# A change to a kernel

A Trainium2 kernel in raw Bass. Each change is traced through the code before it is run; then its result is given, and at the end why.

## The inputs

From the reference program:

~~~python
kernel_name = 'mk_xattn_ffn_d1_seqx_r4_0aba3b'
~~~

The reference program's inputs, by name, type and shape:

~~~text
x: float32 [32, 128, 256]
ctx_1024: float32 [32, 128, 256]
L0_xattn_Wq: float32 [256, 256]
L0_xattn_bq: float32 [256]
L0_xattn_Wk: float32 [256, 256]
L0_xattn_bk: float32 [256]
L0_xattn_Wv: float32 [256, 256]
L0_xattn_bv: float32 [256]
L0_xattn_Wd: float32 [256, 256]
L0_xattn_bd: float32 [256]
L0_ffn_w_red: float32 [256, 16]
L0_ffn_wg: float32 [8, 16]
L0_ffn_W1: float32 [8, 256, 512]
L0_ffn_b1: float32 [8, 512]
L0_ffn_W2: float32 [8, 512, 256]
L0_ffn_b2: float32 [8, 256]
~~~

## The kernel

This version passes the check below. Parts that the changes do not touch are left out, as marked.

~~~python
import concourse.bass as bass
from concourse import mybir
from contextlib import ExitStack
P = 128
C = 256
NH = 16
HD = C // NH
NT = 32
NTOK = NT * P
NE = 8
HID = 512
NG = 16
KC = C // P
# ... lines 14 to 25 left out
NB = P // NH
NC_ = NB // 2
NG_ = NH
# ... lines 29 to 36 left out
R1 = 20
NH1 = R1 // 2
S1 = (R1 * P - NE * (P - 1)) // P + 1
S2 = NS - S1
# ... lines 41 to 44 left out
MIX_AT = NS - 3 - MIX
FAR = 64.0 * P
ROUND = 1.5 * 2.0 ** 23 * P
LAST = NT + 9
FIRST = NT + 2
HOLD = NT - CR
ROUTE = R1 + 7
SLOTS_AT = {t: (t - FIRST,) for t in range(FIRST, LAST + 1)}
NEXT = LAST + 1 - FIRST
MATRIX_AT = (21, 23, 25, 27, 27, 29, 29, 31, 31, 32, 32, 33, 33, 33, 34, 34)
# ... lines 55 to 61 stand in the diff
ROWS_FIRST = 2
DOUBLE = 3
TAKEN_BY_SCALAR = (6, 7, 8, 9, 10, 11)
SCORES_AT = NEXT + 1
# ... lines 66 to 73 stand in the diff
        "scaled score st0 va0 va1 ve rs oh cnt rv selr selp selk invmm texp idg ids ig isc yo yb "
        "oh_a cnt_a cnt_r rv_a selr_a selp_a selk_a invmm_a texp_a idg_a taken_a "
        "gat0 gat1 gat2 gat3 gat4 gat5 xg sca0 sca1 sca2 sca3 w1s w1a gT gsum rsc up hid htr second gtr gel down").split()
def live(t):
    return 0 <= t < NT
def slotted(s):
    return 0 <= s < NS
def mixed(s):
    return MIX_AT <= s < MIX_AT + MIX
def column(s):
    return s if s < MIX_AT else s + NS - MIX_AT - MIX if mixed(s) else s - MIX
def units(s):
    return [S1 + WHOLE + 2 * (s - MIX_AT) + h for h in range(2)] if mixed(s) else [column(s)]
def build(nc, x, xc, wkvT, wqT, wdT, Wd, bkvq, bd, bd_col, w_redT, wgT_in, wg, W1b, W2, b2, out):
    f32, bf16, i32 = mybir.dt.float32, mybir.dt.bfloat16, mybir.dt.int32
    ALU, ACT, AX = mybir.AluOpType, mybir.ActivationFunctionType, mybir.AxisListType.X
    qkv_scr = nc.dram_tensor("qkv_scr", [NT // 2, P, NH, 2, W3], f32, kind="Internal").ap()
    row_scr = nc.dram_tensor("row_scr", [NTOK, ROW], f32, kind="Internal").ap()
    es = ExitStack()
    with es:
        def sb(name, shape, dt=f32):
            return es.enter_context(nc.sbuf_tensor(name, shape, dt))
        S = {n: es.enter_context(nc.semaphore(n)) for n in SEMS}
# ... lines 97 to 108 left out
        mask4 = sb("mask4", [P, NC_])
# ... lines 110 to 112 left out
        io_e = sb("io_e", [P, NT, NE])
        io_m = sb("io_m", [P, NE, NT])
# ... lines 115 to 122 left out
        seg_a = sb("seg_a", [P, NE, R1])
# ... lines 124 to 127 left out
        qkv = [sb(f"qkv{k}", [P, NH, 2, W3]) for k in range(2)]
        ql = [sb(f"ql{k}", [P, NH, 2, W3]) for k in range(2)]
        pad = sb("pad", [P, 3, 4 * C])
        x0 = sb("x0", [P, 2 * NH * P])[:, :]
        kx = x0[:, 0:2 * NG_ * NC_ * HD].rearrange("p (k n) -> p k n", k=2)
        cp = [sb(f"cp{k}", [P, KC, P]) for k in range(2)]
        ax = sb("ax", [P, NG_ * NC_ * HD])
        a2 = [sb(f"a2{k}", [P, C]) for k in range(2)]
        mx = sb("mx", [P, NH])
        sm = sb("sm", [P, NH])
        rsm = sb("rsm", [P, NH])
        oT = sb("oT", [P, KC, P])
# ... lines 140 to 146 left out
        glog = sb("glog", [P, NT, NE])
# ... lines 148 to 150 left out
        bT, bQ, bKV, bO, bY, bA, bL, bX = (bank(n) for n in ("bT", "bQ", "bKV", "bO", "bY", "bA", "bL", "bX"))
        lg = bL[:, 0:C].rearrange("p (g j) -> p g j", g=NH)
# ... lines 153 to 169 left out
        oh = sb("oh", [P, NT, NE], bf16)
        idg = sb("idg", [P, NSP], i32)
        ids = sb("ids", [P, NSP], i32)
        texp = sb("texp", [P, S1 + UNITS], i32)
        ohe = oh[:, :, :].rearrange("p n e -> p e n")
        ohe_a = oh[:, 0:R1, :].rearrange("p n e -> p e n")
# ... lines 176 to 183 left out
        selk_a = [r0[:, 1536 + 320 * k:1856 + 320 * k].bitcast(bf16)[:, 0:3 * S1 * NH1]
                  .rearrange("p (w k n) -> p w k n", w=3, k=S1) for k in range(2)]
        key_a, top_a, inc_a, gtm_a = early(2176, R1, NE), early(2368, R1), early(2400, NE, R1), early(2592, NE, R1)
        pre_a = early(2176, NE, R1)
        full, finc, fexc, pinc, pexc = (early(2784 + 8 * k, NE) for k in range(5))
        exc_a, slot_a, lim_a = early(2824, NE, R1), early(3016, NE, R1), early(3208, NE, R1)
        pos_a, rnd_a = early(3400, R1), early(3432, R1)
        posr_a, posk_a = (early(3568 + 16 * k, 16).bitcast(bf16)[:, 0:R1] for k in range(2))
        tcmp_a, tsum_a, inv2_a = early(3600, S1, NE), early(3744, S1), early(3768, S1)
# ... lines 193 to 196 left out
        key, top, inc, gtm = late(0, NT - R1, NE), late(96, NT - R1), late(128, NE, NT), late(384, NE, NT)
        rest, texc, shift, over, rank, delta, unit = (late(640 + 8 * k, NE) for k in range(7))
        both, inc2 = late(2240, 2 * NE), late(2256, 2 * NE)
        til, odd, tinc, oinc = both[:, 0:NE], both[:, NE:2 * NE], inc2[:, 0:NE], inc2[:, NE:2 * NE]
        last8, far = late(2272, NE), late(2280, R1)
# ... lines 202 to 222 left out
        def spread(in_):
            return in_.unsqueeze(2).broadcast_to((P, NG_, NC_, HD))
        def quarter(t):
            return t.rearrange("p (g c i) -> p g c i", g=NG_, c=NC_)
        mask_k = mask4[:, :].unsqueeze(1).unsqueeze(3).broadcast_to((P, NG_, NC_, HD))
        def sync_setup(eng):
            eng.dma_start(wT[:, :, 2 * C:3 * C], wqT).then_inc(S["ld_wq"], 16)
            eng.dma_start(wT[:, :, 0:2 * C], wkvT).then_inc(S["ld_wkv"], 16)
            eng.dma_start(bqkv[:, :, :].rearrange("p k c -> p (k c)"), bkvq.broadcast_to((P, 3 * C))
                          ).then_inc(S["ld_b"], 16)
        def sync_setup_output(eng):
            eng.dma_start(wst, Wd.rearrange("(a p) c -> p a c", p=P)).then_inc(S["ld_wo"], 16)
            eng.dma_start(wD[:, :, 0:C], wdT).then_inc(S["ld_wd"], 16)
            eng.dma_start(bdb[:, 0:C], bd.rearrange("(o n) -> o n", o=1).broadcast_to((P, C))).then_inc(S["ld_bd"], 16)
# ... lines 237 to 260 left out
        def sync_row(eng, g):
            if live(g):
# ... lines 263 to 269 left out
        def sync_attention(eng):
            sync_inputs(eng)
            for t in range(LAST + 2):
                p = t // 2
                if live(t) and t % 2 == 1:
# ... lines 275 to 280 left out
                if live(t) and t % 2 == 1:
# ... lines 282 to 285 left out
                    for h in range(2):
                        eng.dma_start(ql[p % 2][64 * h:64 * (h + 1), :, :, :],
                                      qkv_scr[p].rearrange("(h c g) x w d -> h x c g (w d)", h=2, c=NC_)[h]
                                      ).then_inc(S[f"ld_q{p % 2}"], 16)
                if not live(t) or t % 2 == 0:
                    sync_matrices(eng, t)
                m = t - B2_IN
                if 0 <= m < B2_PARTS:
# ... lines 294 to 296 left out
                    eng.dma_start(b2b[:, m * h:(m + 1) * h], b2.rearrange("e c -> (e c)").rearrange("(o n) -> o n", o=1)
                                  [:, m * h:(m + 1) * h].broadcast_to((P, h))).then_inc(S["ld_b2"], 16)
# ... lines 299 to 313 left out
        def pool_constants(eng):
# ... lines 315 to 320 left out
            eng.affine_select(out=tri[:, :], in_=tri[:, :], compare_op=ALU.is_gt, fill=-1.0, base=0,
# ... lines 322 to 325 left out
            eng.iota(io_e[:, :, :], [[0, NT], [-1, NE]], base=NE, channel_multiplier=0,
                     allow_small_or_imprecise_dtypes=True)
            eng.iota(io_m[:, :, :], [[0, NE], [P, NT]], base=0, channel_multiplier=0,
# ... lines 329 to 340 left out
        def pool_context(eng, a):
            if live(a):
# ... lines 343 to 348 left out
                for k in range(KC):
                    i_ = eng.tensor_copy(cp[a % 2][:, k, :].rearrange("p (e c h g) -> p e c h g", e=2, c=NC_, h=2),
                                         xcT[:, a % XC, KC + k, :].rearrange("p (h c e g) -> p e c h g", e=2, c=NC_, h=2))
                i_.then_inc(S["cp"], 1)
        def pool_expand(eng, t, z):
# ... lines 354 to 356 left out
            if z > 1:
                eng.wait_ge(S["qk"], z - 1)
            if z == 1:
                eng.wait_ge(S["gx"], 1)
            if 0 <= t - ROUTE - 1 < len(PIECES):
                done, count = PIECES[t - ROUTE - 1]
                eng.wait_ge(S[done], count)
            eng.tensor_tensor(quarter(kx[:, z % 2, :]), spread(ql[z // 2 % 2][:, :, z % 2, 0:HD]), mask_k,
                              ALU.mult).then_inc(S["kx"], 1)
# ... lines 366 to 372 stand in the diff
                if not live(z):
                    pool_context(eng, t + 1)
                if live(n) or live(d):
                    if live(n):
                        eng.wait_ge(S["va0"], n + 1)
                    if live(d):
                        eng.wait_ge(S["va1"], d + 1)
                    eng.tensor_scalar(ve[:, :], va[:, 1:3], EPS, None, ALU.add).then_inc(S["ve"], 1)
                    eng.wait_ge(S["ve"], t + 2)
                    eng.tensor_tensor(cat[d % CR][:, RS:RX + 1], ve[:, :], half2[:, :], ALU.pow).then_inc(S["rs"], 1)
                if live(d):
                    eng.wait_ge(S["rs"], t + 2)
                    eng.tensor_scalar(cat[d % CR][:, NB_:NB_ + 1], cat[d % CR][:, EXT - 1:EXT],
# ... lines 386 to 392 stand in the diff
                    pool_ffn(eng, 0)
                if live(v):
                    if v == 0:
                        eng.wait_ge(S["ld_bd"], 16)
                        eng.wait_ge(S["gxs"], 1)
                    eng.wait_ge(S["qad"], v + 1)
                    eng.tensor_tensor(xt[:, v % XR, :], xt[:, v % XR, :], bdb[:, :], ALU.add).then_inc(S["xb"], 1)
                if live(w):
                    eng.wait_ge(S["gm"], w + 1)
                    eng.tensor_scalar(glog[:, w, :], cat[w % CR][:, C:C + NE], gm[:, :], None,
                                      ALU.add).then_inc(S["gsub"], 1)
# ... lines 404 to 406 left out
        def pool_ffn(eng, s):
            c = s - 4
            gathers = (s,) if s < DOUBLE else (s, s + 1) if s == DOUBLE else (s + 1,)
            if s + 1 != S1:
                for a in gathers:
                    pool_gather(eng, a)
            if slotted(c):
# ... lines 414 to 416 left out
                eng.tensor_copy(isc[k][:, :], (idg if c < S1 else ids)[:, column(c):column(c) + 1]).then_inc(S["isc"], 1)
# ... lines 418 to 423 left out
            if s + 1 == S1:
                pool_gather(eng, S1)
        def pool_gather(eng, a):
            if a == 0:
                eng.wait_ge(S["idg_a"], 1)
                for k in range(CR):
                    eng.wait_ge(S[f"st_r{k}"], len(range(k, R1, CR)) * 16)
            if a == S1:
# ... lines 432 to 435 left out
            if slotted(a):
# ... lines 437 to 444 left out
                eng.indirect_dma_start(gr[k], None, row_scr[0:R1 * P] if a < S1 else row_scr,
# ... lines 446 to 450 left out
        def vector_setup(eng):
            eng.memset(pad[:, :, :], 0.0).then_inc(S["pad0"], 1)
            eng.wait_ge(S["iotas"], 1)
            for wide, row, n in ((io_r, io_r1, P), (io_k, io_k1, NSP)):
                eng.tensor_copy(wide[:, :, :], row[:, :].unsqueeze(2).broadcast_to((P, n, NT // 2))
                                ).then_inc(S["wide"], 1)
            eng.wait_ge(S["ld_g"], 16)
            eng.tensor_tensor(wgs, wgb, wgb, ALU.mult).then_inc(S["gsq"], 1)
            eng.wait_ge(S["gsq"], 1)
            eng.tensor_reduce(nr2[:, :], wgs.rearrange("p (e g) -> p e g", e=NE), AX,
# ... lines 461 to 464 left out
            eng.tensor_tensor(wT[:, :, 2 * C:3 * C], wT[:, :, 2 * C:3 * C],
                              bX[:, 0:C].unsqueeze(1).broadcast_to((P, KC, C)), ALU.add).then_inc(S["wTq"], 1)
            eng.wait_ge(S["ld_gr"], 16)
            eng.tensor_reduce(wsum[:, :], wrT, AX, ALU.add, negate=True).then_inc(S["ctr0"], 1)
            eng.wait_ge(S["ctr0"], 1)
            eng.scalar_tensor_tensor(wrc[0:NG, :, :].rearrange("p a c -> p (a c)"), wsum[:, :].broadcast_to((NG, C)),
                                     1.0 / C, wrT, ALU.mult, ALU.add).then_inc(S["ctr"], 1)
            eng.wait_ge(S["ident"], 1)
            eng.tensor_reduce(mask4[:, :], ident[:, :].rearrange("p (x c) -> p c x", c=NC_), AX,
                              ALU.add).then_inc(S["mask4"], 1)
            eng.wait_ge(S["gpow"], 1)
            eng.wait_ge(S["gmm"], 1)
            eng.tensor_tensor(gate[:, :, 0:NE], bY[:, C:C + KC * NE].rearrange("p (a e) -> p a e", a=KC),
                              nri[:, :].unsqueeze(1).broadcast_to((P, KC, NE)), ALU.mult).then_inc(S["gate"], 1)
        def shared(s1):
            return s1 + 7 < STEADY
# ... lines 481 to 487 stand in the diff
            return sum(1 for s in range(s1 + 1) if blocks(s) > 0)
        def expand(eng, s1):
# ... lines 490 to 495 stand in the diff
                    eng.wait_ge(S["mask4"], 1)
                eng.tensor_tensor(quarter(ax[:, :])[:, :, b:, :],
                                  bA[:, 0:C].rearrange("p (g i) -> p g i", g=NG_).unsqueeze(2)
                                  .broadcast_to((P, NG_, NC_ - b, HD)),
                                  mask4[:, b:].unsqueeze(1).unsqueeze(3).broadcast_to((P, NG_, NC_ - b, HD)),
                                  ALU.mult).then_inc(S["axv"], 1)
        def normed(eng, s0):
            eng.wait_ge(S["exp"], s0 + 1)
            eng.tensor_reduce(sm[:, :].rearrange("p (r c) -> p r c", c=NC_),
                              pr.rearrange("p (r j c) -> p r c j", j=NH, c=NC_), AX, ALU.add).then_inc(S["sm"], 1)
# ... lines 506 to 510 left out
            eng.tensor_tensor(a2[s0 % 2][:, :].rearrange("p (r j c) -> p r j c", j=NH, c=NC_),
                              pr.rearrange("p (r j c) -> p r j c", j=NH, c=NC_),
                              rsm[:, :].rearrange("p (r c) -> p r c", c=NC_).unsqueeze(2)
                              .broadcast_to((P, NC_, NH, NC_)), ALU.mult).then_inc(S["norm"], 1)
# ... lines 515 to 536 left out
        def vector_q(eng, a):
            eng.wait_ge(S["qq"], a + 1)
            eng.wait_ge(S["rs"], a + 1)
            eng.scalar_tensor_tensor(record(a)[:, 1, :, :], bQ[:, 0:C].rearrange("p (x c) -> p x c", c=HD),
                                     cat[(a - 10) % CR][:, RX:RX + 1],
                                     bqkv[:, 2, :].rearrange("p (x c) -> p x c", c=HD), ALU.mult, ALU.add)
# ... lines 543 to 545 left out
        def vector_attention(eng):
            for t in range(LAST + 1):
# ... lines 548 to 557 left out
                    eng.wait_ge(S["gx"], 1)
                    eng.wait_ge(S["ld_bd"], 16)
                    eng.tensor_copy(bdb[:, C:EXT], bY[:, 304:304 + NL])
                    eng.tensor_copy(wD[:, :, C:EXT], bY[:, 320:320 + KC * NL].rearrange("p (a e) -> p a e", a=KC)
                                    ).then_inc(S["gxs"], 1)
                if live(s0):
                    eng.wait_ge(S["qk"], s0 + 1)
                    eng.tensor_reduce(mx[:, :], lg, AX, ALU.max).then_inc(S["mx"], 1)
                    eng.wait_ge(S["mx"], s0 + 1)
                    eng.tensor_tensor(lg, lg, mx[:, :].unsqueeze(2).broadcast_to((P, NH, NH)),
# ... lines 568 to 573 stand in the diff
                    eng.wait_ge(S["wd"], w + 1)
                    eng.wait_ge(S["xb"], w + 1)
                    if w >= CR:
                        eng.wait_ge(S[f"st_r{w % CR}"], w // CR * 16)
                    eng.tensor_tensor(cat[w % CR][:, 0:EXT], bY[:, 0:EXT], xt[:, w % XR, :],
                                      ALU.add).then_inc(S["x2"], 1)
                    eng.wait_ge(S["x2"], w + 1)
                    if w > 0:
                        eng.wait_ge(S["gsub"], w)
                    eng.tensor_reduce(gm[:, :], cat[w % CR][:, C:C + NE], AX, ALU.max,
# ... lines 584 to 597 stand in the diff
                    vector_early(eng, 1)
                if live(s0) and t >= STEADY:
                    normed(eng, s0)
                if t == NT + 8:
                    vector_late(eng, 0)
                for s in SLOTS_AT.get(t, ()):
                    if t > NT + 8:
                        vector_slot(eng, s)
                        continue
                    vector_weights(eng, s)
                    if live(s1 + 1) and t + 1 >= STEADY:
                        expand(eng, s1 + 1)
                    vector_turned(eng, s)
# ... lines 611 to 645 stand in the diff
                after(eng.tensor_tensor(lim_a, pinc.unsqueeze(2).broadcast_to((P, NE, R1)), slot_a, ALU.is_le))
                after(eng.scalar_tensor_tensor(slot_a, lim_a, FAR, slot_a, ALU.mult, ALU.add))
                after(eng.tensor_tensor(slot_a, slot_a, ohe_a, ALU.mult))
            if part == 4:
                after(eng.tensor_reduce(pos_a, slot_a.rearrange("p e n -> p n e"), AX, ALU.add))
# ... lines 651 to 656 stand in the diff
                eng.tensor_scalar(texp[:, 0:S1], tsum_a, float(NE - 1), None, ALU.min).then_inc(S["texp_a"], 1)
            if part in (5, 6):
                k = part - 5
                n = slice(k * NH1, (k + 1) * NH1)
                eng.tensor_tensor(selr_a[k], io_r[:, :, 0:NH1], posr_a[:, n].unsqueeze(1)
                                  .broadcast_to((P, P, NH1)), ALU.is_equal).then_inc(S["selr_a"], 1)
                after(eng.tensor_tensor(selk_a[k][:, 0, :, :], io_k[:, 0:S1, 0:NH1],
                                        posk_a[:, n].unsqueeze(1).broadcast_to((P, S1, NH1)), ALU.is_equal))
                eng.tensor_scalar(selk_a[k][:, 1, :, :], selk_a[k][:, 0, :, :], pid[:, :], None,
                                  ALU.mult).then_inc(S["selp_a"], 1)
# ... lines 667 to 674 stand in the diff
                after(eng.tensor_scalar(inv2_a, bKV[:, 0:S1], -float(P), None, ALU.add))
                eng.scalar_tensor_tensor(idg[:, 0:S1], bKV[:, S1:2 * S1], float(P), inv2_a, ALU.mult,
                                         ALU.add).then_inc(S["idg_a"], 1)
        def vector_late(eng, part):
            def after(i_):
                rv[0] += 1
                i_.then_inc(S["rv"], 1)
                eng.wait_ge(S["rv"], rv[0])
            if part == 0:
                eng.wait_ge(S["gsub"], NT)
                eng.wait_ge(S["pvo"], NT)
                eng.wait_ge(S["taken_a"], 1)
                after(eng.scalar_tensor_tensor(key, glog[:, R1:NT, :], 0.0, io_e[:, R1:NT, :], ALU.is_ge, ALU.mult))
                after(eng.tensor_reduce(top, key, AX, ALU.max))
                eng.tensor_scalar(far, pos_a, float(S1 * P), FAR, ALU.is_lt, ALU.mult)
                eng.tensor_tensor(oh[:, R1:NT, :], key, top.unsqueeze(2).broadcast_to((P, NT - R1, NE)),
                                  ALU.is_equal).then_inc(S["oh"], 1)
            if part == 1:
                eng.wait_ge(S["cnt"], 1)
                after(eng.tensor_tensor_scan(inc.rearrange("p e n -> p (e n)"),
                                             seg[:, :, :].rearrange("p e n -> p (e n)"),
                                             bA[:, 0:NT * NE], 0.0, ALU.mult, ALU.add))
                after(eng.tensor_tensor(rest, inc[:, :, NT - 1], taken[:, :], ALU.subtract))
                after(eng.scalar_tensor_tensor(gtm, rest.unsqueeze(2).broadcast_to((P, NE, NT)), -float(HALF),
                                               io_m[:, :, :], ALU.add, ALU.is_gt))
            if part == 2:
                after(eng.tensor_reduce(til, gtm, AX, ALU.add))
                after(eng.scalar_tensor_tensor(odd, til, float(P), rest, ALU.mult, ALU.is_lt))
                after(eng.tensor_tensor_scan(inc2, one8[:, :], both, 0.0, ALU.mult, ALU.add))
            if part == 3:
                after(eng.tensor_tensor(texc, tinc, til, ALU.subtract))
                eng.tensor_scalar(over, oinc, -2.0 * MIX, 0.0, ALU.add, ALU.max)
                after(eng.scalar_tensor_tensor(shift, texc, float(P), taken[:, :], ALU.mult, ALU.subtract))
                eng.tensor_tensor(rank, over, oinc, ALU.add)
                after(eng.tensor_tensor(exc, shift.unsqueeze(2).broadcast_to((P, NE, NT)), inc, ALU.add))
                eng.scalar_tensor_tensor(rank, tinc, 2.0, rank, ALU.mult, ALU.add)
                after(eng.tensor_tensor(slot, bY[:, 0:NT * NE].rearrange("p (e n) -> p e n", e=NE), exc, ALU.add))
            if part == 4:
                after(eng.scalar_tensor_tensor(lim, tinc.unsqueeze(2).broadcast_to((P, NE, NT)), float(P), slot,
                                               ALU.mult, ALU.is_le))
                after(eng.tensor_scalar(delta, rank, -float(HALF), float(S2 * P), ALU.mult, ALU.add))
            if part == 5:
                after(eng.tensor_tensor(lim, lim, delta.unsqueeze(2).broadcast_to((P, NE, NT)), ALU.mult))
                after(eng.tensor_tensor(slot, slot, lim, ALU.add))
            if part == 6:
                after(eng.tensor_tensor(slot, slot, ohe, ALU.mult))
            if part == 7:
                after(eng.tensor_reduce(pos, slot.rearrange("p e n -> p n e"), AX, ALU.add))
                after(eng.tensor_tensor(pos[:, 0:R1], pos[:, 0:R1], far, ALU.add))
                after(eng.tensor_scalar(rnd, pos, (1.0 - P) / 2, ROUND, ALU.add, ALU.add))
                after(eng.tensor_scalar(posk, rnd, ROUND, None, ALU.subtract))
                after(eng.tensor_tensor(posr, pos, posk, ALU.subtract))
            if part in (8, 10):
                k = (part - 8) // 2
                n = slice(k * NH2, (k + 1) * NH2)
                after(eng.tensor_tensor(selk[k][:, 0, :, :], io_k[:, 0:S2P, :],
                                        posk[:, n].unsqueeze(1).broadcast_to((P, S2P, NH2)), ALU.is_equal))
                eng.tensor_scalar(selk[k][:, 1, :, :], selk[k][:, 0, :, :], pid[:, :], None,
                                  ALU.mult).then_inc(S["selp"], 1)
                eng.tensor_tensor(selk[k][:, 2, :, :], selk[k][:, 0, :, :],
                                  io_n[:, n].unsqueeze(1).broadcast_to((P, S2P, NH2)),
                                  ALU.mult).then_inc(S["selk"], 1)
            if part in (9, 11):
                k = (part - 9) // 2
                n = slice(k * NH2, (k + 1) * NH2)
                eng.tensor_tensor(selr[k], io_r[:, :, :], posr[:, n].unsqueeze(1).broadcast_to((P, P, NH2)),
                                  ALU.is_equal).then_inc(S["selr"], 1)
            if part == 12:
                eng.wait_ge(S["invmm"], 1)
                after(eng.tensor_scalar(inv2, bO[:, 0:S2], -float(P), None, ALU.add))
                after(eng.scalar_tensor_tensor(inv, bO[:, S2P:S2P + S2], float(P), inv2, ALU.mult, ALU.add))
                eng.tensor_scalar(idg[:, S1:NS], inv, 0.0, None, ALU.max).then_inc(S["idg"], 1)
                after(eng.tensor_scalar(emp, bO[:, S2P:S2P + S2], 0.0, float(NTOK + P), ALU.is_equal, ALU.mult))
                eng.tensor_tensor(ids[:, S1:NS], emp, inv, ALU.add).then_inc(S["ids"], 1)
            if part == 13:
                eng.scalar_tensor_tensor(unit, tinc, float(P), delta, ALU.mult, ALU.add)
                eng.tensor_tensor(last8, io_e[:, 0, :], odd, ALU.mult)
                after(eng.scalar_tensor_tensor(tcmp, tinc.unsqueeze(1).broadcast_to((P, UNITS, NE)), float(P),
                                               io_u[:, :].unsqueeze(2).broadcast_to((P, UNITS, NE)),
                                               ALU.mult, ALU.is_le))
                after(eng.tensor_tensor(here, unit.unsqueeze(1).broadcast_to((P, UNITS, NE)),
                                        io_u[:, :].unsqueeze(2).broadcast_to((P, UNITS, NE)), ALU.is_equal))
                after(eng.tensor_tensor(here, here, last8.unsqueeze(1).broadcast_to((P, UNITS, NE)), ALU.mult))
                after(eng.tensor_tensor(tcmp, tcmp, here, ALU.subtract))
                after(eng.tensor_reduce(tsum, tcmp, AX, ALU.add))
                eng.tensor_scalar(texp[:, S1:S1 + UNITS], tsum, float(NE - 1), None, ALU.min).then_inc(S["texp"], 1)
        def vector_slot(eng, s):
            vector_weights(eng, s)
            for part in LATE_UP.get(s, ()):
                vector_late(eng, part)
            vector_turned(eng, s)
            vector_hidden(eng, s)
            for part in LATE_TURNED.get(s, ()):
                vector_late(eng, part)
# ... lines 769 to 771 left out
        def vector_weights(eng, s):
            n = s - 1
            if n == 0:
                eng.wait_ge(S["texp_a"], 1)
                eng.wait_ge(S["ld_w1"], 16 * NE)
            if n == S1:
                eng.wait_ge(S["texp"], 1)
            if slotted(n):
# ... lines 780 to 785 left out
                eng.tensor_scalar(w1s[n % 2], w1f[:, bass.ds(ex * W1W, W1W)], 1.0, None,
                                  ALU.mult).then_inc(S["w1s"], 1)
# ... lines 788 to 800 left out
        def vector_down(eng, s):
# ... lines 802 to 804 left out
            if slotted(b):
                k = b % YR
                eng.tensor_reduce(gsum[b % 2], gr[b % RB][:, C:C + NE], AX, ALU.add).then_inc(S["gsum"], 1)
# ... lines 808 to 810 left out
                for h, eb in enumerate(held_v[b]):
                    n = slice(HALF * h, HALF * (h + 1)) if mixed(b) else slice(0, P)
# ... lines 813 to 818 left out
                eng.scalar_tensor_tensor(yo[k], yb[b % 2], rsc[b % 2], gr[b % RB][:, 0:C],
                                         ALU.mult, ALU.add).then_inc(S["yo"], 1)
# ... lines 821 to 824 left out
        def scalar_attention(eng):
            eng.dma_start(wgb, wg.rearrange("e g -> (e g)").rearrange("(o n) -> o n", o=1)
                          .broadcast_to((P, NE * NG))).then_inc(S["ld_g"], 16)
            eng.dma_start(xcT[:, 0, :, :], xc[0][:, 0, :, :]).then_inc(S["ld_cc"], 16)
            eng.dma_start(xt[:, 0, 0:C], x[0][:, 0, :]).then_inc(S["ld_xx"], 16)
            eng.dma_start(wrT, w_redT).then_inc(S["ld_gr"], 16)
            with nc.allow_non_contiguous_dma("wg transposed, 128 elements"):
                eng.dma_start(wgT[:, :], wgT_in).then_inc(S["ld_gt"], 16)
            eng.wait_ge(S["filled"], 2)
            eng.activation(warm[:, 0:1], half[:, :], ACT.Exp)
            eng.dma_start(xcT[:, 1, :, :], xc[0][:, 1, :, :]).then_inc(S["ld_c0"], 16)
# ... lines 836 to 844 stand in the diff
                    if s0 > 0:
                        eng.wait_ge(S["norm"], s0)
# ... lines 847 to 855 stand in the diff
                        scalar_ffn(eng, s)
                for s in SLOTS_AT.get(t, ()):
# ... lines 858 to 875 stand in the diff
                    if t != FIRST + 2:
                        scalar_ffn(eng, s)
        def scalar_scores(eng):
            eng.wait_ge(S["scaled"], CR)
# ... lines 880 to 885 stand in the diff
                eng.wait_ge(S["pvo"], z - 2)
            if z == 0:
                eng.wait_ge(S["pad0"], 1)
            for h in range(2):
                n = slice(64 * h, 64 * (h + 1))
                i_ = eng.activation(pad[n, z % 3, :].rearrange("p (k g h d) -> p k g h d", k=2, g=NG_, h=2)
                                    [:, :, :, h, :], ql[z // 2 % 2][n, :, z % 2, HD:W3]
                                    .rearrange("p g (k d) -> p k g d", k=2), ACT.Copy)
            i_.then_inc(S["pad"], 1)
        def scalar_row(eng, t, d):
            eng.wait_ge(S["rs"], t + 2)
            r = cat[d % CR][:, RS:RS + 1]
            eng.wait_ge(S["gsub"], d + 1)
            if d < HOLD:
                eng.activation(cat[d % CR][:, C:C + NE], glog[:, d, :], ACT.Exp, scale=r).then_inc(S["score"], 1)
            else:
# ... lines 902 to 908 stand in the diff
            else:
                eng.wait_ge(S["mask4"], 1)
            for b in range(blocks(s1)):
                i_ = eng.activation(quarter(ax[:, :])[:, :, b, :], bA[:, 0:C].rearrange("p (g i) -> p g i", g=NG_),
                                    ACT.Copy, scale=mask4[:, b:b + 1])
            i_.then_inc(S["axs"], 1)
        def scalar_rows(eng, s):
            n = s - 1
            if slotted(n):
# ... lines 918 to 923 left out
        def scalar_second(eng, s):
            j, half = (s - SECOND_AT) // 2, (s - SECOND_AT) % 2
            if 0 <= j < MIX:
# ... lines 927 to 931 left out
                if half == 0:
                    e0 = eng.value_load(texp[0:1, u[0]:u[0] + 1], min_val=0, max_val=NE - 1)
                    eng.activation(first_bias[j], w1f[:, bass.ds(e0 * W1W + KC * HID, KH)], ACT.Copy)
                e1 = eng.value_load(texp[0:1, u[1]:u[1] + 1], min_val=0, max_val=NE - 1)
                if half == 0:
                    eng.activation(second1[j], w1f[:, bass.ds(e1 * W1W, W1W)], ACT.Copy)
                else:
                    eng.activation(second2[j], w2[:, bass.ds(e1 * (KH * C), KH * C)], ACT.Copy).then_inc(S["second"], 1)
        def scalar_weights(eng, s):
            n = s - 1
            if n in TAKEN_BY_SCALAR:
                ex = eng.value_load(texp[0:1, n:n + 1], min_val=0, max_val=NE - 1)
                eng.wait_ge(S["gel"], n - 1)
                eng.activation(w1s[n % 2], w1f[:, bass.ds(ex * W1W, W1W)], ACT.Copy).then_inc(S["w1a"], 1)
        def scalar_ffn(eng, s):
            a = s - 2
            if slotted(a):
# ... lines 949 to 951 left out
                if mixed(a):
                    j = a - MIX_AT
                    eng.wait_ge(S["htr"], j + 1)
                    for k in range(KH):
                        for h, b1 in enumerate((first_bias[j], second1[j][:, KC * HID:W1W])):
                            n = slice(HALF * h, HALF * (h + 1))
                            i_ = eng.activation(hT[a % 2][:, k, n], bA[:, k * P + HALF * h:k * P + HALF * (h + 1)],
# ... lines 959 to 965 left out
        def fill(eng, n, bank_=bX):
            for _ in range(n):
                eng.transpose(bank_[:, 0:P], ident[:, :], ident[:, :])
        def tensor_setup(eng):
# ... lines 970 to 972 left out
            fill(eng, 4, bA)
# ... lines 974 to 998 left out
        def logits(eng, out_, stat, moving):
            for q in range(2):
                for m in range(KC):
                    for r in range(4):
                        g = 8 * q + 4 * m + r
                        i_ = eng.matmul(out_[32 * r:32 * (r + 1), m * P:(m + 1) * P]
                                        .rearrange("p (c q j) -> p c q j", c=NC_, q=2)[:, :, q, :],
# ... lines 1006 to 1018 left out
        def tensor_attention(eng):
            for t in range(LAST + 1):
# ... lines 1021 to 1023 left out
                if live(s0):
# ... lines 1025 to 1029 left out
                if t == ROUTE + 2:
                    eng.wait_ge(S["cnt_r"], 1)
                if live(s1) and t < STEADY:
                    tensor_turn(eng, t, s1)
                if t == FIRST + 2:
                    fill(eng, FILLS_ROWS, bT)
                    tensor_rows(eng, 1)
                if live(w):
                    if w > 0:
                        eng.wait_ge(S["x2"], w)
                    else:
                        eng.wait_ge(S["gxs"], 1)
                        eng.wait_ge(S["ld_wd"], 16)
                    eng.wait_ge(S["oT"], w + 1)
                    for k in range(KC):
                        i_ = eng.matmul(bY[:, 0:EXT], oT[:, k, :], wD[:, k, :], start=(k == 0), stop=(k == KC - 1))
                    i_.then_inc(S["wd"], 1)
                if live(a) and t >= 8:
                    tensor_project(eng, a)
                if t == ROUTE + 7:
                    tensor_inverse_a(eng)
                fill(eng, FILLS.get(t, 0), bT)
                if live(s1):
                    eng.wait_ge(S["axv"], by_vector(s1))
                    eng.wait_ge(S["axs"], by_scalar(s1))
                if t == ROUTE + 1:
                    eng.wait_ge(S["x2"], w + 1)
                    tensor_counts_a(eng)
                if live(s1):
                    if s1 > 0:
                        eng.wait_ge(S["oT"], s1)
                    values(eng, bO, pad[:, s1 % 3, 2 * C:4 * C], ax[:, :]).then_inc(S["pvo"], 1)
                slots = SLOTS_AT.get(t, ())
                for s in slots:
                    tensor_up(eng, s)
                    if live(s1 + 1) and t + 1 >= STEADY:
# ... lines 1066 to 1074 left out
                if t < 7:
                    fill(eng, 3, bA)
# ... lines 1077 to 1090 left out
        def tensor_turn(eng, t, s1):
            eng.wait_ge(S["norm"], s1 + 1)
            if s1 > 0:
                eng.wait_ge(S["axv"], by_vector(s1 - 1))
                eng.wait_ge(S["axs"], by_scalar(s1 - 1))
            for k in range(KC):
                i_ = eng.transpose(bA[:, k * P:(k + 1) * P], a2[s1 % 2][:, k * P:(k + 1) * P], ident[:, :])
            i_.then_inc(S["tr_a"], 1)
        def tensor_gate(eng):
            eng.wait_ge(S["ld_bc"], 16)
            eng.wait_ge(S["ld_wo"], 16)
            for k in range(KC):
                eng.matmul(bY[:, 304:304 + NL], bdm[:, k, :], gate[:, k, :], start=(k == 0), stop=(k == KC - 1))
            for c in range(KC):
                for k in range(KC):
                    i_ = eng.matmul(bY[:, 320 + c * NL:320 + (c + 1) * NL], wst[:, k, c * P:(c + 1) * P], gate[:, k, :],
# ... lines 1107 to 1113 stand in the diff
        def tensor_inverse_a(eng):
            eng.wait_ge(S["kvad"], NT)
            for n in range(R1):
                k = n // NH1
                if n % NH1 == 0:
                    eng.wait_ge(S["selk_a"], k + 1)
                i_ = eng.matmul(bKV[:, 0:2 * S1], selr_a[k][:, :, n % NH1],
                                selk_a[k][:, 1:3, :, n % NH1].rearrange("p w k -> p (w k)"),
                                start=(n == 0), stop=(n == R1 - 1))
            i_.then_inc(S["invmm_a"], 1)
        def tensor_counts(eng):
            eng.wait_ge(S["oh"], 1)
            eng.wait_ge(S["x2"], NT)
            eng.wait_ge(S["axv"], by_vector(NT - 1))
            eng.wait_ge(S["axs"], by_scalar(NT - 1))
            eng.matmul(bY[:, 0:NT * NE], tri[:, :], ohe, start=True, stop=True)
            eng.matmul(bA[:, 0:NT * NE], ones[:, :], ohe, start=True, stop=True).then_inc(S["cnt"], 1)
        def tensor_inverse(eng, lo, hi):
            if lo == 0:
                eng.wait_ge(S["oT"], NT)
            for n in range(lo, hi):
# ... lines 1135 to 1138 left out
                i_ = eng.matmul(bO[:, 0:2 * S2P], selr[k][:, :, n % NH2],
# ... lines 1140 to 1184 left out
        def tensor_hidden(eng, s):
            a = s - 2
            if mixed(a):
                eng.wait_ge(S["hid"], a - MIX_AT + 1)
                eng.wait_ge(S["gel"], a)
                for k in range(KH):
                    i_ = eng.transpose(bA[:, k * P:(k + 1) * P], w1s[a % 2][:, k * P:(k + 1) * P], ident[:, :])
                i_.then_inc(S["htr"], 1)
        def tensor_down(eng, s):
            b = s - 3
            if b == 0:
                eng.wait_ge(S["texp_a"], 1)
                eng.wait_ge(S["ld_w2"], 16 * NE)
            if b == S1:
# ... lines 1199 to 1222 left out
        rv_a, rv, held_v, held_t = [0], [0], {}, {}
# ... lines 1224 to 1269 left out
def laid_out(inputs, np):
    def blocks(w, n):
        return w.reshape(n, P, -1).transpose(1, 0, 2)
    i = {k.replace("L0_xattn_", "").replace("L0_ffn_", ""): np.asarray(v) for k, v in inputs.items()}
    x, ctx = i["x"], i["ctx_1024"]
    def by_channel(w):
        return w.reshape(-1, NH, HD).transpose(0, 2, 1).reshape(-1, C)
    xc = np.stack((x.reshape(NT, P, KC, P), ctx.reshape(NT, P, KC, P)), 2).transpose(0, 4, 2, 3, 1)
    Wd = i["Wd"].reshape(C, 2, KC, 4, HD).transpose(0, 2, 3, 1, 4).reshape(C, C)
    return {
        "x": x.reshape(NT // 2, 2, P, C).transpose(0, 2, 1, 3),
        "xc": xc.reshape(NT // 2, 2, P, 4, P).transpose(0, 2, 1, 3, 4),
        "wkvT": np.concatenate((blocks(by_channel(i["Wk"].T), KC), blocks(i["Wv"].T, KC)), 2),
        "wqT": blocks(by_channel(i["Wq"].T), KC),
        "wdT": blocks(Wd.T, KC),
# ... lines 1285 to 1287 left out
        "bd_col": np.broadcast_to(i["bd"].reshape(KC, P).T[:, :, None], (P, KC, P)),
# ... lines 1289 to 1310 left out
~~~

## The check

Each version is built for the chip and then run in the instruction-level simulator with its race detector on. The run must end, and the outputs must be finite and agree with the reference within bounds. A version can fail by a data race, a semaphore race, a deadlock, NaN or inf, wrong values, a read of memory that it has not written, or a refusal by the build. The simulator fills memory that was never written with NaN and refuses most reads of bytes that still belong to an earlier tile.

## Change 1, to the kernel above

~~~diff
--- before.py
+++ after.py
@@ -55,7 +55,7 @@
 B2_IN = 35
 B2_PARTS = 2
 STEADY = FIRST + 2
-FILLS = {7: 16, 32: 6, 33: 6, 35: 6}
+FILLS = {7: 10, 32: 4, 33: 4, 35: 4}
 FILLS_ROWS = 8
 SECOND_AT = NEXT + 6
 INVERSE_IN = (NEXT + 3, NEXT + 4)
@@ -66,8 +66,14 @@
 LATE_UP = {NEXT - 1: (1,), NEXT: (3,), NEXT + 1: (5,), NEXT + 2: (7,), NEXT + 3: (9,), NEXT + 4: (11,)}
 LATE_TURNED = {NEXT - 1: (2,), NEXT: (4,), NEXT + 1: (6,), NEXT + 2: (8,), NEXT + 3: (10,), NEXT + 5: (13,)}
 BLOCKS_STEADY, BLOCKS_ROUTING, BLOCKS_DRAIN = 3, 4, 2
+TURNED_FIRST = (7, *range(NT, STEADY))
+OUTPUT_FIRST = range(NT, STEADY)
 SELR = NH2 + 2
-PIECES = (("gsub", R1), ("rv_a", 5), ("rv_a", 10), ("rv_a", 13), ("texp_a", 1), ("selk_a", 1), ("taken_a", 1))
+GROUP = 4
+GROUPS = R1 // GROUP
+GROUP_AT = {min(GROUP * g + 13, ROUTE + 1): g for g in range(GROUPS)}
+RV_COUNTS = 2 * GROUPS + 3
+PIECES = (("gsub", R1), ("rv_a", RV_COUNTS), ("rv_a", RV_COUNTS + 5), ("rv_a", RV_COUNTS + 8))
 SEMS = ("ld_xx ld_cc ld_x0 ld_x1 ld_x2 ld_c0 ld_c1 st_q0 st_q1 ld_q0 ld_q1 st_r0 st_r1 st_r2 st_r3 st_r4 ld_wq ld_wkv ld_wd ld_wo ld_g ld_gr ld_gt ld_b ld_bd "
         "ld_bc ld_w1 ld_w2 ld_b2 filled ident iotas const cp mask4 pad0 nmax gpow ctr0 ctr gmm gate gx gxs "
         "wqs wTq gsq nr2 wide qq kv kvad qad xb kx pad qk mx lsub exp sm rsm norm tr_a axv axs pvo oT wd x2 nb gm gsub "
@@ -366,7 +372,7 @@
         def pool_attention(eng):
             for t in range(-1, LAST + 1):
                 n, v, w, d, z = t + 1, t - 2, t - 8, t - 9, t - 5
-                if live(z) and t >= NT:
+                if t >= FIRST and live(z):
                     pool_expand(eng, t, z)
                 if t == -1:
                     pool_norm(eng)
@@ -386,7 +392,7 @@
                                       cat[d % CR][:, RS:RS + 1], C ** 0.5, ALU.mult, ALU.mult).then_inc(S["nb"], 1)
                 if t == 0:
                     pool_constants(eng)
-                if live(z) and t < NT:
+                if live(z) and t < FIRST:
                     pool_expand(eng, t, z)
                     pool_context(eng, t + 1)
                 if t == FIRST:
@@ -481,7 +487,7 @@
         def blocks(s1):
             if not shared(s1):
                 return 0
-            return BLOCKS_DRAIN if s1 + 7 >= FIRST else BLOCKS_ROUTING if s1 + 7 >= ROUTE else BLOCKS_STEADY
+            return BLOCKS_DRAIN if s1 + 7 >= FIRST else BLOCKS_ROUTING if s1 + 7 >= ROUTE or s1 == 0 else BLOCKS_STEADY
         def by_vector(s1):
             return sum(1 for s in range(s1 + 1) if blocks(s) < NC_)
         def by_scalar(s1):
@@ -490,6 +496,8 @@
             b = blocks(s1)
             if b < NC_:
                 eng.wait_ge(S["tr_a"], s1 + 1)
+                if 0 < b and s1 + 7 in TURNED_FIRST:
+                    eng.wait_ge(S["axs"], by_scalar(s1))
                 if s1 > 0:
                     eng.wait_ge(S["pvo"], s1)
                 else:
@@ -568,6 +576,8 @@
                                       ALU.subtract).then_inc(S["lsub"], 1)
                 if live(s1) and t < STEADY:
                     expand(eng, s1)
+                if t == ROUTE + 7:
+                    vector_early(eng, 7)
                 if live(s0) and t <= ROUTE:
                     normed(eng, s0)
                 if live(w):
@@ -584,14 +594,16 @@
                                       negate=True).then_inc(S["gm"], 1)
                 if live(s0) and ROUTE < t < STEADY:
                     normed(eng, s0)
-                if t == ROUTE + 1:
-                    vector_early(eng, 0)
+                if t in GROUP_AT:
+                    vector_choice(eng, GROUP_AT[t])
                 if live(a) and t >= 7:
                     vector_kv(eng, a)
                     if live(a + 2):
                         vector_stats(eng, a + 2)
-                if ROUTE + 1 < t <= ROUTE + 7:
+                if ROUTE + 1 < t < ROUTE + 7:
                     vector_early(eng, t - ROUTE)
+                if t == ROUTE + 7:
+                    vector_early(eng, 8)
                 if live(a) and t >= 7:
                     vector_q(eng, a)
                 if t == ROUTE + 1:
@@ -611,35 +623,39 @@
                     vector_down(eng, s)
         def record(a):
             return qkv[a // 2 % 2][:, :, a % 2, :].rearrange("p x (w c) -> p w x c", c=HD)
-        def vector_early(eng, part):
+        def routed(eng):
             def after(i_):
                 rv_a[0] += 1
                 i_.then_inc(S["rv_a"], 1)
                 eng.wait_ge(S["rv_a"], rv_a[0])
-            if part == 0:
+            return after
+        def vector_choice(eng, g):
+            after = routed(eng)
+            n = slice(GROUP * g, GROUP * (g + 1))
+            if g == 0:
                 eng.wait_ge(S["const"], 1)
                 eng.wait_ge(S["wide"], 2)
-                eng.wait_ge(S["gsub"], R1)
-                after(eng.scalar_tensor_tensor(key_a, glog[:, 0:R1, :], 0.0, io_e[:, 0:R1, :], ALU.is_ge, ALU.mult))
-                after(eng.tensor_reduce(top_a, key_a, AX, ALU.max))
-                eng.tensor_tensor(oh[:, 0:R1, :], key_a, top_a.unsqueeze(2).broadcast_to((P, R1, NE)),
-                                  ALU.is_equal).then_inc(S["oh_a"], 1)
+            eng.wait_ge(S["gsub"], GROUP * (g + 1))
+            after(eng.scalar_tensor_tensor(key_a[:, n, :], glog[:, n, :], 0.0, io_e[:, n, :], ALU.is_ge, ALU.mult))
+            after(eng.tensor_reduce(top_a[:, n], key_a[:, n, :], AX, ALU.max))
+            eng.tensor_tensor(oh[:, n, :], key_a[:, n, :], top_a[:, n].unsqueeze(2).broadcast_to((P, GROUP, NE)),
+                              ALU.is_equal).then_inc(S["oh_a"], 1)
+        def vector_early(eng, part):
+            after = routed(eng)
             if part == 1:
                 eng.wait_ge(S["cnt_a"], 1)
+                eng.tensor_copy(pre_a, bA[:, C:C + NE * R1].rearrange("p (e n) -> p e n", e=NE)
+                                ).then_inc(S["cnt_r"], 1)
                 after(eng.tensor_tensor_scan(inc_a.rearrange("p e n -> p (e n)"),
                                              seg_a[:, :, :].rearrange("p e n -> p (e n)"),
                                              bY[:, EXT:EXT + NE * R1], 0.0, ALU.mult, ALU.add))
-                eng.tensor_copy(pre_a, bA[:, C:C + NE * R1].rearrange("p (e n) -> p e n", e=NE)
-                                ).then_inc(S["cnt_r"], 1)
-                after(eng.scalar_tensor_tensor(gtm_a, inc_a[:, :, R1 - 1:R1].broadcast_to((P, NE, R1)), 1.0 - P,
-                                               io_m[:, :, 0:R1], ALU.add, ALU.is_gt))
-                after(eng.tensor_reduce(full, gtm_a, AX, ALU.add))
+                after(eng.tensor_scalar(fexc, inc_a[:, :, R1 - 1], (1.0 - P) / 2, ROUND, ALU.add, ALU.add))
+                after(eng.tensor_scalar(full, fexc, ROUND, None, ALU.subtract))
             if part == 2:
                 after(eng.tensor_tensor_scan(finc, one8[:, 0:NE], full, 0.0, ALU.mult, ALU.add))
                 after(eng.tensor_tensor(fexc, finc, full, ALU.subtract))
-                after(eng.tensor_scalar(pinc, finc, float(P), float(S1 * P), ALU.mult, ALU.min))
-                after(eng.scalar_tensor_tensor(exc_a, fexc.unsqueeze(2).broadcast_to((P, NE, R1)), float(P), inc_a,
-                                               ALU.mult, ALU.add))
+                after(eng.tensor_scalar(pinc, finc, float(S1 * P), None, ALU.min))
+                after(eng.tensor_tensor(exc_a, fexc.unsqueeze(2).broadcast_to((P, NE, R1)), inc_a, ALU.add))
                 eng.wait_ge(S["cnt_r"], 1)
                 after(eng.tensor_tensor(slot_a, pre_a, exc_a, ALU.add))
             if part == 3:
@@ -651,6 +667,7 @@
                 after(eng.tensor_scalar(rnd_a, pos_a, (1.0 - P) / 2, ROUND, ALU.add, ALU.add))
                 after(eng.tensor_scalar(posk_a, rnd_a, ROUND, None, ALU.subtract))
                 after(eng.tensor_tensor(posr_a, pos_a, posk_a, ALU.subtract))
+            if part == 8:
                 after(eng.tensor_tensor(tcmp_a, pinc.unsqueeze(1).broadcast_to((P, S1, NE)),
                                         io_k[:, 0:S1, 0:1].broadcast_to((P, S1, NE)), ALU.is_le))
                 after(eng.tensor_reduce(tsum_a, tcmp_a, AX, ALU.add))
@@ -667,8 +684,7 @@
                 eng.tensor_tensor(selk_a[k][:, 2, :, :], selk_a[k][:, 0, :, :],
                                   io_n[:, n].unsqueeze(1).broadcast_to((P, S1, NH1)),
                                   ALU.mult).then_inc(S["selk_a"], 1)
-            if part == 6:
-                after(eng.tensor_scalar(pexc, fexc, float(P), float(S1 * P), ALU.mult, ALU.min))
+                after(eng.tensor_scalar(pexc, fexc, float(S1 * P), None, ALU.min))
                 eng.tensor_tensor(taken[:, :], pinc, pexc, ALU.subtract).then_inc(S["taken_a"], 1)
             if part == 7:
                 eng.wait_ge(S["invmm_a"], 1)
@@ -836,9 +852,7 @@
             eng.dma_start(xt[:, 1, 0:C], x[0][:, 1, :]).then_inc(S["ld_x0"], 16)
             for t in range(LAST + 1):
                 a, z, s0, s1, w, d = t, t - 5, t - 6, t - 7, t - 8, t - 9
-                if live(z) and t >= NT:
-                    scalar_pad(eng, z)
-                if live(s1) and shared(s1) and NT <= t < FIRST:
+                if live(s1) and t in TURNED_FIRST:
                     scalar_expand(eng, s1)
                 if live(s0):
                     eng.wait_ge(S["lsub"], s0 + 1)
@@ -847,9 +861,9 @@
                     eng.activation(pr.rearrange("p (m e j c) -> p m c e j", m=KC, e=2, j=NH),
                                    bL[:, 0:C].rearrange("p (m c e j) -> p m c e j", m=KC, c=NC_, e=2),
                                    ACT.Exp, scale=HD ** -0.5).then_inc(S["exp"], 1)
-                if live(s1) and shared(s1) and not NT <= t < FIRST:
+                if live(s1) and shared(s1) and t not in TURNED_FIRST:
                     scalar_expand(eng, s1)
-                if live(z) and t < NT:
+                if live(z):
                     scalar_pad(eng, z)
                 if t == FIRST + 3:
                     for s in SLOTS_AT[FIRST + 2]:
@@ -858,18 +872,15 @@
                     if s >= ROWS_FIRST:
                         scalar_rows(eng, s)
                         scalar_weights(eng, s)
+                if live(s1) and t in OUTPUT_FIRST:
+                    scalar_output(eng, s1)
                 if live(w):
                     eng.wait_ge(S["gm"], w + 1)
                     moments(eng, w)
                 if live(d):
                     scalar_row(eng, t, d)
-                if live(s1):
-                    eng.wait_ge(S["pvo"], s1 + 1)
-                    if s1 > 0:
-                        eng.wait_ge(S["wd"], s1)
-                    eng.activation(oT[:, :, :].rearrange("p m (i b) -> p m i b", i=NH),
-                                   bO[:, 0:C].rearrange("p (m b i) -> p m i b", m=KC, i=NH),
-                                   ACT.Copy).then_inc(S["oT"], 1)
+                if live(s1) and t not in OUTPUT_FIRST:
+                    scalar_output(eng, s1)
                 for s in SLOTS_AT.get(t, ()):
                     if s < ROWS_FIRST:
                         scalar_rows(eng, s)
@@ -880,6 +891,13 @@
             for d in range(HOLD, NT):
                 eng.activation(cat[d % CR][:, C:C + NE], gsc[:, d - HOLD, :], ACT.Exp).then_inc(S["score"], 1)
                 eng.wait_ge(S["score"], d + 1)
+        def scalar_output(eng, s1):
+            eng.wait_ge(S["pvo"], s1 + 1)
+            if s1 > 0:
+                eng.wait_ge(S["wd"], s1)
+            eng.activation(oT[:, :, :].rearrange("p m (i b) -> p m i b", i=NH),
+                           bO[:, 0:C].rearrange("p (m b i) -> p m i b", m=KC, i=NH),
+                           ACT.Copy).then_inc(S["oT"], 1)
         def scalar_pad(eng, z):
             eng.wait_ge(S[f"ld_q{z // 2 % 2}"], (z // 4 + 1) * 32)
             if z > 2:
@@ -902,7 +920,7 @@
                 eng.activation(gsc[:, d - HOLD, :], glog[:, d, :], ACT.Copy, scale=r).then_inc(S["scaled"], 1)
         def scalar_expand(eng, s1):
             eng.wait_ge(S["tr_a"], s1 + 1)
-            if blocks(s1) < NC_:
+            if blocks(s1) < NC_ and s1 + 7 not in TURNED_FIRST:
                 eng.wait_ge(S["axv"], by_vector(s1))
             if s1 > 0:
                 eng.wait_ge(S["pvo"], s1)
@@ -1107,7 +1125,7 @@
                                     start=(k == 0), stop=(k == KC - 1))
             i_.then_inc(S["gx"], 1)
         def tensor_counts_a(eng):
-            eng.wait_ge(S["oh_a"], 1)
+            eng.wait_ge(S["oh_a"], GROUPS)
             eng.wait_ge(S["const"], 1)
             eng.matmul(bA[:, C:C + NE * R1], tri[:, :], ohe_a, start=True, stop=True)
             eng.matmul(bY[:, EXT:EXT + NE * R1], ones[:, :], ohe_a, start=True, stop=True).then_inc(S["cnt_a"], 1)
~~~

### Trace

1. The diff, hunk by hunk.
- FILLS shortened (filler transposes into bT).
- New tables: TURNED_FIRST = (7, 32..35), OUTPUT_FIRST = 32..35, GROUP 4, GROUPS 5, GROUP_AT; PIECES cut from 7 to 4.
- Pool: `pool_expand` is taken first only from t = 34.
- `blocks`: s1 = 0 becomes 4; `expand` may wait on axs.
- Vector: part 0 is replaced by `vector_choice` per group; part 7 moves earlier at t = 34; part 8 is new.
- `vector_early`: oh_a count; the pre_a copy and cnt_r move ahead of the scan; full, finc and fexc change units; pexc, pinc and exc_a follow.
- Scalar: pad, expand and output are reordered.
- `tensor_counts_a`: waits for oh_a 5.

2. Groups. R1 = 20 and ROUTE = 27, so GROUP_AT = {13:0, 17:1, 21:2, 25:3, 28:4}, with five distinct keys. Group 0 waits gsub 4 at t = 13 (w = 5), group 3 waits 16 at w = 17, and group 4 waits 20 at w = 20. Pool gives each gsub after gm, which the vector engine has already issued. oh_a reaches 5 at t = 28, before kv, and the tensor engine waits 5. No cycle forms here. The memory under `early(2176...)` is touched from t = 13 instead of t = 28; the definition of `early` is left out, so no fault can be shown.

3. rv_a values. Five groups of two make 10 and part 1 adds three (scan, fexc, full): 13 = RV_COUNTS. Part 2 has five, giving 18; part 3 has three, giving 21. PIECES names 13, 18 and 21 for t = 29, 30, 31, and the vector engine reaches them at t = 28, 29, 30. The counts agree. Old entries four to six waited on texp_a, selk_a and taken_a; the printed pool code reads none of those results in `pool_expand`.

4. Does the rounding give the same tiles? ROUND = 1.5·2^30, where an fp32 step is 128. A count 128k + r with r in 0..127 gives 128k + r − 63.5, which rounds to 128k. The old test, cnt − 127 > 128n, also counted floor(cnt/128). full is now scaled by P, so `exc_a` adds fexc directly, while `pinc` and `pexc` only clamp to S1·P. These values match; fexc as scratch is overwritten in part 2.

5. s1 = 0 with blocks 4. by_vector(0) = 0 and by_scalar(0) = 1. The vector engine loses its own mask4 wait. Its first read is at s1 = 1 after pvo 1; pvo 1 follows axs 1, and the scalar engine waited mask4 before that. The chain covers the read.

6. Shared reads of bA at t = 34 and 35. Blocks are 2, so scalar does columns 0 and 1 after tr_a with no axv wait, and the vector engine does 2 and 3 after `eng.wait_ge(S["axs"], by_scalar(s1))`, 28 for s1 = 27. That separates the two engines on the bank. The next turn waits for both counts. At t = 32 and 33 blocks are 4 and scalar works alone.

7. Could the scalar reorder lock up? At t = 34 it takes expand(27), which needs tr_a 28, then exp(28), which needs lsub 29. The tensor engine issues logits(28) and then turn(27), with norm 28 from t = 33. The vector engine issues lsub before it waits axs. `scalar_output(27)` waits pvo 28, whose ax inputs come from expand. No ring is seen. pad z waits pvo z − 2, given one trip earlier.

8. Part 7 at t = 34 waits invmm_a. The tensor engine reaches `tensor_inverse_a` after wd(26), needing x2 26, oT 27 and selk_a 2, all from t ≤ 33. Part 8 then writes tcmp_a and texp; `vector_weights` first waits texp_a at s = 1, t = 35. idg_a now precedes part 8, but tcmp_a (3600..3703), tsum_a (3744..) and inv2_a (3768..) are disjoint.

9. Part 1 at t = 28. The old order was scan of `bY[:, EXT:EXT + NE * R1]`, then the copy of bA with `then_inc(S["cnt_r"], 1)`. The new order is copy with cnt_r first, then the scan. cnt_r has one tensor-side waiter: `if t == ROUTE + 2: eng.wait_ge(S["cnt_r"], 1)`. It used to mean that both bA and bY had been read; a vector queue is strict FIFO, so the copy's completion followed the scan. Now it covers bA alone. What else holds the tensor engine off bY?

10. Tensor at t = 29 after cnt_r: turn(22) waits norm 23, axv by_vector(21) and axs 22. norm 23 is given by `normed(22)` at vector t = 28, ahead of choice and part 1. Then w = 21: `wait_ge(S["x2"], w)` asks 21, given for w = 20 at vector t = 28, also ahead of part 1. `wait_ge(S["oT"], w + 1)` asks 22, from scalar_output(21), which depends on pvo 22 and wd 21. Then `eng.matmul(bY[:, 0:EXT], ...)` writes bY. None of these follows the scan.

11. Could an indirect chain do it? logits(23) at t = 29 needs kx 24, from pool at t = 28, whose PIECES entry is gsub 20. The rv_a 13 entry gates kx for z = 24, used at tensor t = 30. The projection of a = 29 comes after the wd matmul in the printed order. The logits waits themselves are partly left out; nothing printed gives them a reason to wait on rv_a. So the vector scan's read of bY at columns EXT upward and the PE write at columns 0..EXT−1 are unordered, in one bank on all four quadrants. The Trainium skill's PSUM page says a TensorE write and a VectorE access to the same bank and quadrant collide even at disjoint columns. It also says to guard by bank rather than address.

12. Weighing. Arithmetic, counts, the axs/axv swap and the part 7 move close on their lines. The moved cnt_r removes the sole printed order between the scan of bY and the wd matmul of w = 21. The two transposes and oT wait may delay that matmul, but delay is not an order. The forecast is a data race, a PSUM bank conflict on bY at t = 28/29.

Verdict before the run: it fails with a data race (chance of passing: 21 in 100).

### Result

The version failed with a data race.

~~~text
PsumBankConflict: PSUM bank conflict (core 0): PE WRITE(bY) and the earlier DVE READ(bY) both use PSUM bank 4, partitions 0-31, and nothing orders them: the earlier instruction is DVE instruction #355 and engine PE is only synchronized with DVE instructions through #354.
Prior Instruction I-2470 : DVE TensorScalarPtr out=[dt.float32@r0_set+2400:[[3800, 128], [1, 160]]] in=[dt.float32@seg_a_set:[[160, 128], [1, 160]], 0, dt.float32@bY_set+265:[[512, 128], [1, 160]]] op0=AluOpType.mult reverse0=False op1=AluOpType.add reverse1=False apply_transpose=False is_tensor_scalar_addr=False is_scalar_tensor_tensor=True is_tensor_tensor_scan=True negate_second_output=False  update:S[rv_a]++1
Current Instruction I-6809 :  PE Matmult wait:S[oT]>=22 out=[dt.float32@bY_set:[[512, 128], [1, 265]]] in=[dt.float32@wD_set:[[530, 128], [1, 265]], dt.float32@oT_set:[[256, 128], [1, 128]]] start_tensor_calc=True stop_tensor_calc=False tile_size=(128, 128) tile_position=(0, 0) 
~~~

## Trying a fix

Steps 9 to 11 already found this. DVE #355 is the scan of bY from column 265 (EXT), 160 columns; PE is synchronized through #354, the pre_a copy that raises cnt_r. The unordered PE write is the bY[:, 0:EXT] matmul, waiting oT 22. The repair must make cnt_r cover the scan again.

~~~diff
--- before.py
+++ after.py
@@ -645,9 +645,9 @@
             if part == 1:
                 eng.wait_ge(S["cnt_a"], 1)
-                eng.tensor_copy(pre_a, bA[:, C:C + NE * R1].rearrange("p (e n) -> p e n", e=NE)
-                                ).then_inc(S["cnt_r"], 1)
                 after(eng.tensor_tensor_scan(inc_a.rearrange("p e n -> p (e n)"),
                                              seg_a[:, :, :].rearrange("p e n -> p (e n)"),
                                              bY[:, EXT:EXT + NE * R1], 0.0, ALU.mult, ALU.add))
+                eng.tensor_copy(pre_a, bA[:, C:C + NE * R1].rearrange("p (e n) -> p e n", e=NE)
+                                ).then_inc(S["cnt_r"], 1)
                 after(eng.tensor_scalar(fexc, inc_a[:, :, R1 - 1], (1.0 - P) / 2, ROUND, ALU.add, ALU.add))
                 after(eng.tensor_scalar(full, fexc, ROUND, None, ALU.subtract))
~~~

The scan completes before the copy, and the tensor engine's wait on cnt_r at t = 29 precedes its bY matmul, so both banks are released. rv_a still reaches 13 after part 1, and cnt_r still rises once. Remaining risks lie after t = 29: the reordered bA reads, part 7 at t = 34, and the pexc and taken lines, which now run in both parts 5 and 6. Their values repeat and same-engine waits separate them, so passing is likely. Chance of passing: 85 in 100.

The patched version passed the check.

The run confirms the restored order in the simulator; it was not run on a chip. The patch cures the race and gives up only the early cnt_r. "The repair must make cnt_r cover the scan again" is too strong: a tensor-side wait on rv_a could supply the order too. The pexc and taken lines that now also run in part 5 could go back under `if part == 6:`; no run tested that hunk alone.

## Why change 1 failed

The Trainium skill's PSUM page gives the rule: a TensorE write and a VectorE read overlapping in time in one bank and quadrant raise PSUM_COLLISION, disjoint columns included, and the read mostly returns wrong data. Before the change the scan was waited for through rv_a before the copy was issued, so cnt_r stood for both reads. On a chip the fault shows only if the two overlap in time.

The trace in hindsight. The verdict was right. Steps 9 and 10 decided it, and they hold: the moved cnt_r, then the waits of the matmul for w = 21, none of which follows the scan. Recounted, rv_a 13, 18 and 21 and axs 28 for s1 = 27 hold too. Step 11 leaned on logits waits that are left out; the message settles that nothing there orders the scan. The patched version keeps the regrouping, the rounding, the axs/axv swap and the part 7 move, so the doubts in steps 2, 4, 6, 7 and 8 close for this check. The trace passed over the removed `if part == 6:`, which did no harm here.

To carry over. When an instruction that carries a semaphore increment moves ahead of another access on its engine, list every waiter of that semaphore, check which accesses the increment no longer covers, and look for another wait that orders them. In PSUM, judge by bank and quadrant and not by column.
